# A change to a kernel

A Trainium2 kernel in raw Bass for eight cores. Each change is traced through the code before it is run; then its result is given, and at the end why.

## The inputs

From the reference program:

~~~python
kernel_name = 'mk_seq_preln_d1_jaxref_1024_6810e4'
def setup_inputs(seed: int = 0):
    np.random.seed(seed)
    _w = jnp.asarray
    def _L0_attn_setup():
        import jax, jax.numpy as jnp
        import numpy as np
        D_MODEL = 1024
        N_HEAD = 16
        HEAD_DIM = D_MODEL // N_HEAD
        LN_EPS = 1e-05
        def _split_heads(y, B, T):
            return y.reshape(B, T, N_HEAD, HEAD_DIM).transpose(1, 0, 2, 3)
        def _layernorm(y, gamma, beta):
            mu = jnp.mean(y, axis=-1, keepdims=True)
            var = jnp.mean(jnp.square(y - mu), axis=-1, keepdims=True)
            return (y - mu) * jax.lax.rsqrt(var + LN_EPS) * gamma + beta
        key = jax.random.key(seed)
        ks = jax.random.split(key, 8)
        B, T = (2, 2048)
        s = 1.0 / np.sqrt(D_MODEL)
        x = jax.random.normal(ks[0], (B, T, D_MODEL), dtype=jnp.float32)
        Wq = jax.random.uniform(ks[1], (D_MODEL, D_MODEL), jnp.float32, -s, s)
        Wk = jax.random.uniform(ks[2], (D_MODEL, D_MODEL), jnp.float32, -s, s)
        Wv = jax.random.uniform(ks[3], (D_MODEL, D_MODEL), jnp.float32, -s, s)
        Wg = jax.random.uniform(ks[4], (D_MODEL, D_MODEL), jnp.float32, -s, s)
        Wo = jax.random.uniform(ks[5], (D_MODEL, D_MODEL), jnp.float32, -s, s)
        gamma = jnp.ones((D_MODEL,), jnp.float32)
        beta = jnp.zeros((D_MODEL,), jnp.float32)
        return {'x': x, 'Wq': Wq, 'Wk': Wk, 'Wv': Wv, 'Wg': Wg, 'Wo': Wo, 'gamma': gamma, 'beta': beta}
    _L0_attn_in = _L0_attn_setup()
    def _L0_ffn_setup():
        import jax, jax.numpy as jnp
        import numpy as np
        DIM = 1024
        HIDDEN = 3072
        SCALE = 1.0 / 127.0
        def _dequant(w_int, dtype):
            return w_int.astype(dtype) * jnp.asarray(SCALE, dtype)
        key = jax.random.key(seed)
        k_x, k_g, k_u, k_d = jax.random.split(key, 4)
        x = jax.random.normal(k_x, (4, 2048, DIM), dtype=jnp.float32)
        w_gate = jax.random.randint(k_g, (HIDDEN, DIM), -127, 128, dtype=jnp.int32)
        w_up = jax.random.randint(k_u, (HIDDEN, DIM), -127, 128, dtype=jnp.int32)
        w_down = jax.random.randint(k_d, (DIM, HIDDEN), -127, 128, dtype=jnp.int32)
        return {'x': x, 'w_gate': w_gate, 'w_up': w_up, 'w_down': w_down}
    _L0_ffn_in = _L0_ffn_setup()
    _d = {
        "L0_attn_x": _L0_attn_in["x"],
        "L0_attn_Wq": _L0_attn_in["Wq"],
        "L0_attn_Wk": _L0_attn_in["Wk"],
        "L0_attn_Wv": _L0_attn_in["Wv"],
        "L0_attn_Wg": _L0_attn_in["Wg"],
        "L0_attn_Wo": _L0_attn_in["Wo"],
        "L0_attn_gamma": _L0_attn_in["gamma"],
        "L0_attn_beta": _L0_attn_in["beta"],
        "L0_ffn_w_gate": _L0_ffn_in["w_gate"],
        "L0_ffn_w_up": _L0_ffn_in["w_up"],
        "L0_ffn_w_down": _L0_ffn_in["w_down"],
    }
    _x0 = _d["L0_attn_x"]
    _d["L0_attn_x"] = jax.random.normal(jax.random.fold_in(jax.random.key(seed), 1), (1, 16384, 1024), dtype=_x0.dtype)
    del _x0
    return _d
~~~

## The kernel

This version passes the check below. Parts that the changes do not touch are left out, as marked.

~~~python
import numpy as np
import concourse.bass as bass
import concourse.mybir as mybir
from concourse.bass_utils import run_bass_kernel_spmd
F32 = mybir.dt.float32
BF16 = mybir.dt.bfloat16
I32 = mybir.dt.int32
AF = mybir.ActivationFunctionType
ALU = mybir.AluOpType
NCORES = 8
D = 1024
C = 64
TILE = 128
T_OWN = 2048
WU = 256
T_ALL = T_OWN + WU
HID = 3072
NHC = HID // TILE
SCL = 1.0 / 127.0
EPS = 1e-5
NW = 18
NT = [2, 4, 4, 4, 4]
TB = [0, 2, 6, 10, 14]
NG = 5
V_RING = 7
NS = 6
NKT = 2
F_EARLY = 6
def group_of(w):
    return 0 if w < 2 else 1 + (w - 2) // 4
def place(w):
    return w if w < 2 else (w - 2) % 4
def projections(g):
    a, n = TB[g], NT[g]
    out = []
    values = [(a + i, hf) for i in range(n) for hf in range(2)]
    for p in range(8):
        out.append(("G", g, p))
        if p not in (2, 3) or g == NG - 1:
            out += [("V", *v) for v in values[0:1]]
            del values[0:1]
        if p:
            out.append(("L", g, p - 1))
    out += [("L", g, 7), ("ec", g)]
    out += [("K", g, p) for p in range(8)]
    if g:
        out += [("Q", g, p) for p in range(8)]
    out += [("V", *v) for v in values]
    return out
def hidden_order():
    early = [(hc, t4) for h3 in range(0, F_EARLY, 3) for t4 in range(2) for hc in range(h3, h3 + 3)]
    early += [(hc, 2) for hc in range(F_EARLY)]
    late = [(hc, 3) for hc in (*range(2, F_EARLY), 0, 1)]
    rest = [(hc, t4) for hc in range(F_EARLY, NHC) for t4 in range(4)]
    return early, late, rest
def order():
    out = []
    tiles = ("G", "V", "K", "Q", "F", "KT")
    def take(queue, n):
        got = []
        while queue and n:
            got.append(queue.pop(0))
            n -= got[-1][0] in tiles
        while queue and queue[0][0] not in tiles and not n:
            got.append(queue.pop(0))
        return got
    out += [("ln1", 0), ("ln1", 1), ("warm", 30, 7), ("n1", 0), ("T", 0, -2)]
    for w in range(1, NS):
        out += [("warm", 7 if w == 1 else 5, 7), ("n1", w)]
        out += [("ln1", w + 1)] * (w + 1 < NS) + [("T", w, -2)]
    gates = [(g, p) for hf in range(2) for g in range(2) for p in range(4 * hf, 4 * hf + 4)]
    for i, u in enumerate(gates):
        out += [("G", *u)] + [("L", *gates[i - 1])] * (i > 0)
    values = [("V", w, hf) for w in range(NS) for hf in range(2)]
    out += take(values, 1) + [("L", *gates[-1]), ("ec", 0), ("ec", 1)] + take(values, 4)
    out += [("ln1", 6), ("n1", 6)] + take(values, 3) + [("ln1", 7), ("n1", 7)] + values
    out += [("K", 0, p) for p in range(8)] + [("KT", 0, -1), ("KT", 1, -1)]
    for p in range(8):
        out.append(("K", 1, p))
        if p in (0, 2):
            out.append(("T", 6 + p // 2, -2))
        elif p in (3, 5):
            out += [("ln1", 8 + p // 5), ("n1", 8 + p // 5)]
    rest = [("Q", 1, p) for p in range(8)]
    out += [("A", 0), ("vs", 2)] + take(rest, 1) + [("T", 8, -2), ("ln1", 10), ("n1", 10), ("wo",), ("xr", 2), ("xr", 3)] + take(rest, 2)
    out += [("A", 1)] + take(rest, 1) + [("KT", 2, -2)]
    for j in range(4):
        out += take(rest, 1) + [("wm", j)] * (j < 2)
    out += [("T", 9, -2), ("wm", 2), ("wm", 3)]
    early, late, last = hidden_order()
    weights = {12: (0, 1), 13: (2, 3), 14: (4, 5)}
    rows = {12: (0, 1, 2, 3), 13: (4, 5, 6, 7), 14: (8, 9)}
    for g in range(1, NG):
        if g + 1 < NG:
            queue = projections(g + 1)
            if g + 1 == NG - 1:
                queue += [("F", *early[0], "g"), ("F", *early[0], "u")]
            counts = [(3, 2, 1, 0, 2)] * 4
        else:
            queue = [("F", hc, t4, k) for hc, t4 in early[1:] for k in "gu"]
            counts = [(3, 3, 0, 0, 1)] * 4
        for i in range(4):
            w = TB[g] + i
            n = counts[i]
            out.append(("A", w))
            out += [("wgu", hc, w) for hc in weights.get(w, ())]
            out += take(queue, 1)
            if w == 2:
                out += [("wm", 4), ("wm", 5)]
            if w + 1 < NW:
                out.append(("KT", w + 1, w))
            out += take(queue, n[0] - 1)
            out.append(("B", w))
            if w == 2:
                out += [("wm", 6), ("wm", 7)]
            out += [("x2t", r) for r in rows.get(w, ())]
            out += take(queue, 1)
            out += [("Y", w, w), ("ry", w)]
            out += take(queue, 1)
            if w >= 3:
                out.append(("X2", w - 1, w))
            out += take(queue, n[1] - 2)
            if w + 9 < NW:
                out.append(("ln1", w + 9))
            out += take(queue, n[2])
            if w + 9 < NW:
                out.append(("n1", w + 9))
            out.append(("C", w))
            out += take(queue, n[3])
            out.append(("ln2", w))
            out += take(queue, 2 if w == NW - 1 else 1)
            if w + 8 < NW:
                out.append(("T", w + 8, w))
            out += take(queue, n[4] - 1)
            out.append(("n2", w))
            if w + 2 < NW:
                out.append(("xr", w + 2))
        out += queue
    out.append(("X2", NW - 1, NW - 1))
    out += [("F", hc, t4, k) for hc, t4 in late for k in "gu"]
    for i, (hc, t4) in enumerate(last):
        if t4 == 0:
            out.append(("wgu", hc))
        out += [("F", hc, t4, "g"), ("F", hc, t4, "u")]
        if t4 == 2 and hc % 2 == 0 and 3 <= hc // 2 < 11:
            out.append(("wd", hc // 2 - 3))
    out += [("rs", 0), ("rs", 1)]
    for ts in range(16):
        out += [("D", ts, 0), ("D", ts, 1)]
        if ts + 2 < 16:
            out.append(("rs", ts + 2))
    return out
class Own:
    def __init__(self, sem):
        self.n = {}
        self.last = (sem, 0)
    def saw(self, sem, n=None):
        self.n[sem.name] = n or self.n.get(sem.name, 0) + 1
        self.last = (sem, self.n[sem.name])
def build_program():
    nc = bass.Bass("TRN2", target_bir_lowering=False)
    xs = nc.dram_tensor("xs", [T_ALL, D], F32, kind="ExternalInput")
    wqT = nc.dram_tensor("wqT", [D, D], F32, kind="ExternalInput")
    wkT = nc.dram_tensor("wkT", [D, D], F32, kind="ExternalInput")
    wvT = nc.dram_tensor("wvT", [D, D], F32, kind="ExternalInput")
    wgT = nc.dram_tensor("wgT", [2 * TILE, 8 * 512], F32, kind="ExternalInput")
    woT = nc.dram_tensor("woT", [D, D], F32, kind="ExternalInput")
    gamT = nc.dram_tensor("gamT", [TILE, 8], F32, kind="ExternalInput")
    betT = nc.dram_tensor("betT", [TILE, 8], F32, kind="ExternalInput")
    wgi = nc.dram_tensor("wgi", [HID, D], I32, kind="ExternalInput")
    wui = nc.dram_tensor("wui", [HID, D], I32, kind="ExternalInput")
    wdi = nc.dram_tensor("wdi", [HID, D], I32, kind="ExternalInput")
    out = nc.dram_tensor("out", [T_OWN, D], F32, kind="ExternalOutput")
    x2d = nc.dram_tensor("x2d", [T_OWN, D], F32)
    a2d = nc.dram_tensor("a2d", [10 * TILE, D], BF16)
    tri = np.triu(np.ones((C, C), np.float32))
    maskt = nc.inline_tensor(np.tile(tri, (2, 8)), "mask_rep")
    squares = [np.eye(TILE, dtype=np.float32), np.ones((TILE, TILE), np.float32)]
    sqt = nc.inline_tensor(np.concatenate(squares, 1), "squares")
    KB = 1024
    BASE = 16512
    def at(name, cols, dtype, kb):
        return nc.alloc_sbuf_tensor_at(name, [TILE, cols], dtype, offset=int(BASE + kb * KB))
    s_wg = at("s_wg", 8 * D, BF16, 0)
    s_wk = at("s_wk", 8 * D, BF16, 16)
    s_wq = at("s_wq", 8 * D, BF16, 32)
    s_wv = at("s_wv", 8 * D, BF16, 48)
    s_wo = at("s_wo", 8 * D, BF16, 64)
    s_xT = [at(f"s_xT{i}", 4096, BF16, 80 + 8 * i) for i in range(2)]
    s_q = [at(f"s_q{i}", 4096, BF16, 96 + 8 * i) for i in range(2)]
    s_k = [at(f"s_k{i}", 4096, BF16, 112 + 8 * i) for i in range(2)]
    s_V = [at(f"s_V{i}", D, BF16, 128 + 2 * i) for i in range(V_RING)]
    s_VS = [at(f"s_VS{i}", D, BF16, 142 + 2 * i) for i in range(2)]
    s_km = [at(f"s_km{i}", D, BF16, 146 + 2 * i) for i in range(2)]
    s_x = [at(f"s_x{i}", D, F32, 150 + 4 * i) for i in range(2)]
    s_xn = [at(f"s_xn{i}", D, BF16, 158 + 2 * i) for i in range(2)]
    s_e = [at(f"s_e{i}", 512, F32, kb) for i, kb in enumerate((162, 164, 166))]
    s_S = [at(f"s_S{i}", 512, BF16, 168 + i) for i in range(2)]
    s_P = [at(f"s_P{i}", D, BF16, 170 + 2 * i) for i in range(2)]
    s_y = at("s_y", D, BF16, 174)
    s_yT = at("s_yT", D, BF16, 176)
    s_h = [at(f"s_h{i}", 512, BF16, 180 + i) for i in range(3)]
    s_ht = at("s_ht", 512, F32, 183)
    s_xr = [at(f"s_xr{i}", D, F32, 185 + 4 * i) for i in range(2)]
    s_a2 = [at(f"s_a2{i}", D, BF16, 193 + 2 * i) for i in range(2)]
    s_mask = at("s_mask", 512, BF16, 197)
    s_bw = at("s_bw", D, BF16, 198)
    s_ec = [at(f"s_ec{i}", 64, F32, 200 + 0.25 * i) for i in range(2)]
    s_c = at("s_c", 2 * TILE, BF16, 202.25)
    c_id, c_ones = s_c[:, 0:TILE], s_c[:, TILE:2 * TILE]
    s_on = at("s_on", 512, BF16, 178)
    s_eps = at("s_eps", 1, F32, 202)
    s_gam = at("s_gam", 8, F32, 201)
    s_bet = at("s_bet", 8, F32, 201.0625)
    s_st = [at(f"s_st{i}", 32, F32, 201.125 + 0.125 * i) for i in range(6)]
    s_gb = at("s_gb", D, BF16, 170)
    s_gm = at("s_gm", D, F32, 193)
    s_xs = [s_x[0], s_x[1], s_xr[0], s_xr[1], at("s_xs4", D, F32, 170), at("s_xs5", D, F32, 174)]
    s_x2T = [at(f"s_x2T{i}", 4096, BF16, kb) for i, kb in enumerate((0, 8, 48, 56))]
    s_wgu = [at(f"s_wgu{i}", 2048, BF16, kb) for i, kb in enumerate((16, 20, 24, 28, 162, 158))]
    hff_kb = [32, 36, 40, 44, 88, 92]
    hff_kb += [kb for kb in range(64, 144, 4) if kb not in hff_kb]
    s_hff = [at(f"s_hff{i}", 2048, BF16, hff_kb[i]) for i in range(NHC)]
    s_wd = at("s_wd", NHC * D, BF16, 144)
    s_x2 = [at(f"s_x2{i}", D, F32, 192 + 4 * i) for i in range(2)]
    s_act = [at(f"s_act{i}", 512, F32, 203 + 2 * i) for i in range(2)]
    s_aT = [at(f"s_aT{i}", D, BF16, 203 + 2 * i) for i in range(2)]
    p_ring = [nc.alloc_psum_tensor(f"p_r{i}", [TILE, 512], F32) for i in range(4)]
    p_b = [nc.alloc_psum_tensor(f"p_b{i}", [TILE, 512], F32) for i in range(2)]
    p_s = [nc.alloc_psum_tensor(f"p_s{i}", [TILE, 512], F32) for i in range(2)]
    S = nc.alloc_semaphore
    w_in = {n: S(f"w_{n}") for n in ("wg0", "wg1", "wk", "wv", "wq", "wo", "sq", "c")}
    x_in = [S(f"x_in{i}") for i in range(NS)]
    gm_in, bw_in = S("gm_in"), S("bw_in")
    xr_in = [S(f"xr_in{i}") for i in range(2)]
    x2_out = [S(f"x2_out{i}") for i in range(2)]
    a2_out = [S(f"a2_out{i}") for i in range(2)]
    x2t_in = [S(f"x2t_in{i}") for i in range(3)]
    wgu_in = [S(f"wgu_in{i}") for i in range(6)]
    wd_in = S("wd_in")
    rs_in = [S(f"rs_in{i}") for i in range(2)]
    o_out = [S(f"o_out{i}") for i in range(2)]
    pe_g, pe_v, pe_k, pe_q = S("pe_g"), S("pe_v"), S("pe_k"), S("pe_q")
    pe_wo, pe_qk, pe_st, pe_y = S("pe_wo"), S("pe_qk"), S("pe_st"), S("pe_y")
    pe_t, pe_kt, pe_ty, pe_t2 = S("pe_t"), S("pe_kt"), S("pe_ty"), S("pe_t2")
    pe_o, pe_f, pe_d = S("pe_o"), S("pe_f"), S("pe_d")
    a_e, a_S, a_E, a_v, a_y, a_si = S("a_e"), S("a_S"), S("a_E"), S("a_v"), S("a_y"), S("a_si")
    a_r1 = S("a_r1")
    a_xn, a_a2, a_m, a_ry = S("a_xn"), S("a_a2"), S("a_m"), S("a_ry")
    v_m, v_s1, v_k, v_q, v_ec = S("v_m"), S("v_s1"), S("v_k"), S("v_q"), S("v_ec")
    v_bw, v_wo, v_mask, v_add, v_h = S("v_bw"), S("v_wo"), S("v_mask"), S("v_add"), S("v_h")
    v_xn, v_c, v_v = S("v_xn"), S("v_c"), S("v_v")
    tx, tk, ty, t2 = S("tx"), S("tk"), S("ty"), S("t2")
    v_yv, v_gm = S("v_yv"), S("v_gm")
    v_ys, v_o, v_s2, v_hff, v_res = S("v_ys"), S("v_o"), S("v_s2"), S("v_hff"), S("v_res")
    g_vs, g_xb, g_gb = S("g_vs"), S("g_xb"), S("g_gb")
    steps = order()
    RING = {"T": 1, "KT": 1, "Y": 1, "X2": 1, "G": 1, "V": 1, "K": 1, "Q": 1, "F": 1, "D": 1, "C": 2, "wo": 2}
    p_ring = p_ring + p_b + p_s
    bank = {}
    n_ring = 0
    n_banks = 8
    for st in steps:
        if st == ("A", 0):
            n_ring, n_banks = 0, 4
        for i in range(RING.get(st[0], 0)):
            bank[(*st, i)] = n_ring % n_banks
            n_ring += 1
    f_at = {}
    for st in steps:
        if st[0] == "F" and st[3] == "g":
            f_at[st[1:3]] = len(f_at)
    n_of = {}
# ... lines 274 to 278 left out
    def decays(g):
        return 1 + max(n_of[(g, p)] for p in range(8))
    def real(w):
        return w - 2
    def by_scalar(kind, at_w):
        if at_w < 0:
            return at_w == -2
        return kind == "Y" if at_w >= TB[-1] else place(at_w) >= 2
    def values_in(e, w):
        if w < NS:
            e.wait_ge(v_v, 2 * (w + 1))
        else:
            e.wait_ge(a_v, 2 * (w - NS + 1))
    def as_turned(b):
        return p_ring[b][:].bitcast(BF16)
    def xt_of(w):
        g, wl = group_of(w), place(w)
        return s_xT[g % 2][:].rearrange("p (j q c) -> p j q c", j=8, q=4)[:, :, wl, :]
    def rows_free(e, w):
        g = group_of(w)
        if g >= 2:
            e.wait_ge(pe_v, 2 * TB[g - 1])
            e.wait_ge(pe_k, 8 * (g - 1))
            e.wait_ge(pe_q, 8 * (g - 2))
    def x2t_of(r):
        return s_x2T[r // 4][:].rearrange("p (j q c) -> p j q c", j=8, q=4)[:, :, r % 4, :]
    def st_of(w):
        return s_st[w if w < NS else w % 2]
    def wgu_of(hc):
        return (4 + hc, 1) if hc < 2 else ((hc - 2) % 4, (hc - 2) // 4 + 1)
    def rows_of(w):
        if w < NS:
            return s_xs[w], x_in[w], 16
        return s_x[w % 2], x_in[w % 2], 16 * ((w - NS) // 2 + 2)
    def centre(e, j, sem):
        for hf in range(2):
            part = s_wo[:, D * j + 512 * hf:D * j + 512 * (hf + 1)]
            e.scalar_tensor_tensor(part, part, s_gam[:, j:j + 1], s_gm[:, 512 * hf:512 * (hf + 1)],
                                   ALU.mult, ALU.subtract).then_inc(sem, 1)
    def attention_over(e):
        e.wait_ge(pe_o, 32)
        e.wait_ge(a_a2, 16)
        e.wait_ge(x2_out[0], 16 * 8)
        e.wait_ge(x2_out[1], 16 * 8)
        e.wait_ge(t2, 16)
    def tensor_program(t):
        busy = [None] * 8
        def ring(key):
            b = bank[key]
            if busy[b] is not None:
                t.wait_ge(*busy[b])
            return b
        for st in steps:
            kind = st[0]
            if kind == "warm":
                t.wait_ge(v_m, 1)
                for _ in range(st[1]):
                    t.matmul(p_ring[st[2]][:], s_h[0][:, 0:TILE], s_h[0][:], start=True, stop=True)
            elif kind == "T":
                w = st[1]
                if w == 0:
                    t.wait_ge(w_in["sq"], 16)
                t.wait_ge(*((v_xn, w + 1) if w < NS else (a_xn, w - NS + 1)))
                b = ring((*st, 0))
                for q in range(8):
# ... lines 344 to 391 left out
            elif kind == "V":
# ... lines 393 to 401 left out
                mm.then_inc(pe_v, 1)
                busy[b] = (v_v, 2 * w + hf + 1) if w < NS else (a_v, 2 * (w - NS) + hf + 1)
            elif kind in ("K", "Q"):
                g, p = st[1:]
# ... lines 406 to 531 left out
    def vector_program(v):
        own = Own(v_m)
        def moments(src, st, sem):
            for hf in range(2):
                v.bn_stats(st[:, 6 * hf:6 * hf + 6], src[:, 512 * hf:512 * (hf + 1)]).then_inc(v_m, 1)
                own.saw(v_m)
            v.wait_ge(*own.last)
            v.bn_aggr(st[:, 12:14], st[:, 0:12]).then_inc(v_m, 1)
            own.saw(v_m)
            v.wait_ge(*own.last)
            v.tensor_scalar(st[:, 15:16], st[:, 12:13], -1.0, None, ALU.mult).then_inc(sem, 1)
            own.saw(sem)
# ... lines 544 to 552 left out
        for st in steps:
            kind = st[0]
            if kind == "ln1":
                w = st[1]
                x, sem, n = rows_of(w)
                v.wait_ge(sem, n)
                if w >= NS:
                    v.wait_ge(*((v_xn, w - NS + 1) if w < NS + 2 else (a_xn, w - NS - 1)))
                moments(x, st_of(w), v_s1)
            elif kind == "n1" and st[1] < NS:
                w = st[1]
                sm = s_st[w]
                v.wait_ge(a_r1, w + 1)
                if w >= 2:
                    v.wait_ge(pe_t, w - 1)
                v.tensor_scalar(s_xn[w % 2][:], s_xs[w][:], sm[:, 12:13], sm[:, 14:15],
                                ALU.subtract, ALU.mult).then_inc(v_xn, 1)
                own.saw(v_xn)
# ... lines 571 to 601 left out
            elif kind == "L":
# ... lines 603 to 610 left out
                own.saw(v_c)
            elif kind == "V" and st[1] < NS:
                w, hf = st[1:]
                v.wait_ge(pe_v, 2 * w + hf + 1)
# ... lines 615 to 727 left out
                own.saw(v_res)
    def scalar_program(s):
        own = Own(a_m)
        def roots(sm, sem):
            s.activation(sm[:, 16:17], sm[:, 13:14], AF.Ln, bias=s_eps[:]).then_inc(a_m, 1)
            own.saw(a_m)
            s.wait_ge(*own.last)
            s.activation(sm[:, 14:15], sm[:, 16:17], AF.Exp, scale=-0.5).then_inc(sem, 1)
            own.saw(sem)
        def normed(dst, src, sm, free, sem):
            roots(sm, a_m)
            s.wait_ge(*own.last)
            s.activation(sm[:, 17:18], sm[:, 15:16], AF.Copy, scale=sm[:, 14:15]).then_inc(a_m, 1)
            own.saw(a_m)
            s.wait_ge(*own.last)
            if free is not None:
                s.wait_ge(*free)
            s.activation(dst[:], src[:], AF.Identity, scale=sm[:, 14:15], bias=sm[:, 17:18]).then_inc(sem, 1)
            own.saw(sem)
        s.wait_ge(v_m, 2)
        s.activation(s_st[5][:, 16:17], s_eps[:], AF.Ln).then_inc(a_m, 1)
        own.saw(a_m)
        for st in steps:
            kind = st[0]
            if kind == "G":
                n = n_of[st[1:]]
                nt = NT[st[1]] * TILE
                s.wait_ge(pe_g, n + 1)
                if n >= 3:
                    s.wait_ge(a_E, 2 * (n - 2))
                s.activation(s_e[n % 3][:, 0:nt], p_ring[bank[(*st, 0)]][:, 0:nt], AF.Exp, scale=-1.0).then_inc(a_e, 1)
                s.wait_ge(a_e, n + 1)
                if n >= 2:
                    s.wait_ge(v_c, n - 1)
                s.activation(s_S[n % 2][:, 0:nt], s_e[n % 3][:, 0:nt], AF.Ln, bias=1.0).then_inc(a_S, 1)
            elif kind == "ln1" and st[1] < NS:
                w = st[1]
                s.wait_ge(v_s1, w + 1)
                roots(s_st[w], a_r1)
            elif kind == "n1" and st[1] >= NS:
                w = st[1]
                s.wait_ge(v_s1, w + 1)
                normed(s_xn[w % 2], s_x[w % 2], s_st[w % 2], (pe_t, w - 1), a_xn)
            elif kind == "ry":
                r = st[1] - 2
                s.wait_ge(v_yv, r + 1)
                roots(s_st[2 + r % 2], a_ry)
            elif kind == "n2":
                w = st[1]
                r = w - 2
                s.wait_ge(v_s2, r + 1)
                if r < 2:
                    free = (v_wo, 16)
                else:
                    free = (pe_t2, r - 1)
                normed(s_a2[w % 2], s_xr[w % 2], s_st[4 + w % 2], free, a_a2)
            elif kind == "L":
                g, p = st[1:]
                n = n_of[(g, p)]
                nt = NT[g] * TILE
                s.wait_ge(v_c, n + 1)
                if g >= 2 and p == 0:
                    if g > 2:
                        s.wait_ge(pe_y, real(TB[g - 1]))
                    else:
                        s.wait_ge(pe_st, 4)
                cum = s_e[n % 3][:, 0:nt]
                s.activation(s_q[g % 2][:, 512 * p:512 * p + nt], cum, AF.Exp, scale=-1.0).then_inc(a_E, 1)
                s.activation(s_k[g % 2][:].rearrange("p (w q t) -> p w q t", q=8, t=TILE)[:, 0:NT[g], p, :],
                             cum.rearrange("p (w t) -> p w t", t=TILE), AF.Exp, scale=1.0).then_inc(a_E, 1)
            elif kind == "V" and st[1] >= NS:
                w, hf = st[1:]
                s.wait_ge(pe_v, 2 * w + hf + 1)
                if w >= V_RING and hf == 0:
                    s.wait_ge(pe_st, 2 * (w - V_RING + 1))
                    if w - V_RING >= 2:
                        s.wait_ge(pe_y, real(w - V_RING) + 1)
                        s.wait_ge(g_vs, 2 * (real(w - V_RING) + 1))
                s.activation(s_V[w % V_RING][:, 512 * hf:512 * (hf + 1)], p_ring[bank[(*st, 0)]][:],
                             AF.Copy).then_inc(a_v, 1)
            elif kind == "B":
                w = st[1]
                r = w - 2
                if r:
                    s.wait_ge(pe_ty, r)
                s.wait_ge(pe_y, r + 1)
                for hp in range(2):
                    s.activation(s_y[:].rearrange("p (q e o) -> p q e o", q=8, o=C)[:, :, hp, :],
                                 p_b[hp][:].rearrange("p (q o) -> p q o", o=C), AF.Copy).then_inc(a_y, 1)
            elif kind == "T" and by_scalar(*st[::2]):
                w = st[1]
                s.wait_ge(pe_t, w + 1)
                rows_free(s, w)
                s.activation(xt_of(w), as_turned(bank[(*st, 0)]).rearrange("p (j c) -> p j c", j=8),
                                 AF.Copy).then_inc(tx, 1)
            elif kind == "KT" and by_scalar(*st[::2]):
                w = st[1]
                s.wait_ge(pe_kt, w + 1)
                if w >= 2:
                    s.wait_ge(pe_st, 2 * (w - 1))
                s.activation(s_km[w % 2][:], as_turned(bank[(*st, 0)]), AF.Copy).then_inc(tk, 1)
            elif kind == "Y" and by_scalar(*st[::2]):
                r = st[1] - 2
                s.wait_ge(pe_ty, r + 1)
                if r:
                    s.wait_ge(pe_o, 2 * r)
                s.activation(s_yT[:], as_turned(bank[(*st, 0)]), AF.Copy).then_inc(ty, 1)
            elif kind == "X2" and by_scalar(*st[::2]):
                r = st[1] - 2
                s.wait_ge(pe_t2, r + 1)
                if r < 10:
                    if r >= 2:
                        s.wait_ge(a2_out[r % 2], 16 * (r // 2))
                    s.activation(s_aT[r % 2][:], as_turned(bank[(*st, 0)]), AF.Copy).then_inc(t2, 1)
                else:
                    s.wait_ge(pe_v, 2 * NW)
                    s.activation(x2t_of(r), as_turned(bank[(*st, 0)]).rearrange("p (j c) -> p j c", j=8),
                                 AF.Copy).then_inc(t2, 1)
            elif kind == "F" and st[3] == "g":
                hc, t4 = st[1:3]
                i = f_at[(hc, t4)]
                s.wait_ge(pe_f, 2 * i + 1)
                if i == 0:
                    s.wait_ge(a2_out[0], 16 * 5)
                    s.wait_ge(a2_out[1], 16 * 5)
                if i >= 2:
                    s.wait_ge(v_hff, i - 1)
                s.activation(s_act[i % 2][:], p_ring[bank[(*st, 0)]][:], AF.Silu, scale=SCL).then_inc(a_si, 1)
    def sync_program(sy):
        def load_x(w):
            x, sem, n = rows_of(w)
            if w >= NS:
                sy.wait_ge(*((v_xn, w - NS + 1) if w < NS + 2 else (a_xn, w - NS - 1)))
            sy.dma_start(out=x[:], in_=xs.ap()[TILE * w:TILE * (w + 1), :]).then_inc(sem, 16)
        load_x(0)
        load_x(1)
        for st in steps:
            kind = st[0]
            if kind == "n1" and NS - 2 <= st[1] < NS:
                sy.wait_ge(v_xn, st[1] + 1)
                load_x(st[1] + 2)
            elif kind == "n1" and st[1] >= NS:
                w = st[1]
                if w + 2 < NW:
                    load_x(w + 2)
            elif kind == "wo":
                sy.wait_ge(v_gm, 2)
                sy.dma_start(out=s_gm[64:128, :], in_=s_gm[0:64, :]).then_inc(gm_in, 16)
                sy.wait_ge(v_bw, 2)
                sy.dma_start(out=s_bw[0:64, :], in_=s_bw[64:128, :]).then_inc(bw_in, 16)
            elif kind == "xr":
                w = st[1]
                r = w - 2
                if r < 2:
                    sy.wait_ge(v_xn, w + 1)
                else:
                    sy.wait_ge(x2_out[w % 2], 16 * (r // 2))
                    sy.wait_ge(a_a2, r - 1)
                sy.dma_start(out=s_xr[w % 2][:], in_=xs.ap()[TILE * w:TILE * (w + 1), :]).then_inc(xr_in[w % 2], 16)
            elif kind == "ln2":
                w = st[1]
                r = w - 2
                sy.wait_ge(v_o, 2 * (r + 1))
                sy.dma_start(out=x2d.ap()[TILE * r:TILE * (r + 1), :], in_=s_xr[w % 2][:]).then_inc(x2_out[w % 2], 16)
            elif kind == "X2" and st[1] < 12:
                r = st[1] - 2
                sy.wait_ge(t2, r + 1)
                sy.dma_start(out=a2d.ap()[TILE * r:TILE * (r + 1), :], in_=s_aT[r % 2][:]).then_inc(a2_out[r % 2], 16)
            elif kind == "x2t":
                r = st[1]
                if r < 8:
                    sy.wait_ge(pe_g, 8 * NG)
                else:
                    sy.wait_ge(pe_v, 2 * NW)
                sy.wait_ge(a2_out[r % 2], 16 * (r // 2 + 1))
                sy.dma_start(out=x2t_of(r), in_=a2d.ap()[TILE * r:TILE * (r + 1), :].rearrange(
                    "p (j c) -> p j c", j=8)).then_inc(x2t_in[r // 4], 16)
            elif kind == "rs":
                ts = st[1]
                if ts == 0:
                    attention_over(sy)
                if ts >= 2:
                    sy.wait_ge(o_out[ts % 2], 16 * (ts // 2))
                sy.dma_start(out=s_x2[ts % 2][:], in_=x2d.ap()[TILE * ts:TILE * (ts + 1), :]).then_inc(rs_in[ts % 2], 16)
            elif kind == "D" and st[1] == 15:
                ts, hf = st[1:]
                sy.wait_ge(v_res, 2 * ts + hf + 1)
                sy.dma_start(out=out.ap()[TILE * ts:TILE * (ts + 1), 512 * hf:512 * (hf + 1)],
                             in_=s_x2[ts % 2][:, 512 * hf:512 * (hf + 1)]).then_inc(o_out[ts % 2], 16)
            elif kind == "D" and st[2] == 1:
                ts = st[1]
                sy.wait_ge(v_res, 2 * (ts + 1))
                sy.dma_start(out=out.ap()[TILE * ts:TILE * (ts + 1), :], in_=s_x2[ts % 2][:]).then_inc(o_out[ts % 2], 16)
        sy.wait_ge(o_out[0], 16 * 8)
        sy.wait_ge(o_out[1], 16 * 9)
    def gpsimd_program(g_):
        def load_w(s_w, w, sem):
            g_.dma_start(out=s_w[:].rearrange("p (i e) -> p i e", i=8),
                         in_=w.ap().rearrange("(i p) e -> p i e", p=TILE)).then_inc(sem, 16)
        g_.dma_start(out=s_c[:], in_=sqt.ap()).then_inc(w_in["sq"], 16)
        for w in range(2, NS):
            g_.dma_start(out=s_xs[w][:], in_=xs.ap()[TILE * w:TILE * (w + 1), :]).then_inc(x_in[w], 16)
        for hf in range(2):
            g_.dma_start(out=s_wg[:, 4096 * hf:4096 * (hf + 1)],
                         in_=wgT.ap()[TILE * hf:TILE * (hf + 1), :]).then_inc(w_in[f"wg{hf}"], 16)
        g_.dma_start(out=s_mask[:], in_=maskt.ap()).then_inc(w_in["c"], 16)
        g_.dma_start(out=s_gam[:], in_=gamT.ap()).then_inc(w_in["c"], 16)
        g_.dma_start(out=s_bet[:], in_=betT.ap()).then_inc(w_in["c"], 16)
        load_w(s_wv, wvT, w_in["wv"])
        load_w(s_wk, wkT, w_in["wk"])
        load_w(s_wq, wqT, w_in["wq"])
        load_w(s_wo, woT, w_in["wo"])
        own = Own(g_vs)
        def swap_v(w):
            r = w - 2
            values_in(g_, w)
            if r >= 2:
                g_.wait_ge(pe_y, r - 1)
            for par in range(2):
                if own.last[1]:
                    g_.wait_ge(*own.last)
                g_.tensor_copy(s_VS[w % 2][64 * par:64 * (par + 1), :],
                               s_V[w % V_RING][64 * (1 - par):64 * (2 - par), :]).then_inc(g_vs, 1)
                own.saw(g_vs)
        g_.wait_ge(w_in["c"], 16 * 3)
        g_.wait_ge(w_in["sq"], 16)
        g_.wait_ge(v_xn, NS - 1)
        for j in range(8):
            for i, (col, sc) in enumerate(((s_gam, 1.0 / D), (s_bet, 1.0))):
                at_b = TILE * j + 64 * i
                ins = g_.tensor_scalar(s_gb[:, at_b:at_b + 64], c_ones[:, 0:64], col[:, j:j + 1], sc,
                                       ALU.mult, ALU.mult)
        ins.then_inc(g_gb, 1)
        own.saw(g_gb)
        for st in steps:
            kind = st[0]
            if kind == "vs":
                swap_v(st[1])
            elif kind == "A" and 2 <= st[1] < NW - 1:
                swap_v(st[1] + 1)
            elif kind == "xr":
                w = st[1]
                r = w - 2
                g_.wait_ge(xr_in[w % 2], 16 * (r // 2 + 1))
                if r == 0:
                    g_.wait_ge(bw_in, 16)
                if own.last[1]:
                    g_.wait_ge(*own.last)
                g_.tensor_tensor(s_xr[w % 2][:], s_xr[w % 2][:], s_bw[:], ALU.add).then_inc(g_xb, 1)
                own.saw(g_xb)
            elif kind == "wgu":
                hc = st[1]
                slot = wgu_of(hc)[0]
                if hc < F_EARLY:
                    g_.wait_ge(pe_ty, st[2] - 1)
                if hc == 0:
                    g_.wait_ge(pe_g, 8 * NG)
                    g_.wait_ge(a_E, 16 * NG)
                elif hc == 2:
                    g_.wait_ge(pe_k, 8 * NG)
                elif hc >= F_EARLY:
                    g_.wait_ge(pe_f, 2 * (max(f_at[(hc - 4, t4)] for t4 in range(4)) + 1))
                for at_w, w in ((0, wgi), (D, wui)):
                    g_.dma_start(out=s_wgu[slot][:, at_w:at_w + D],
                                 in_=w.ap()[TILE * hc:TILE * (hc + 1), :]).then_inc(wgu_in[slot], 16)
            elif kind == "wd":
                i = st[1]
                if i == 0:
                    attention_over(g_)
                g_.dma_start(
                    out=s_wd[:, 3 * D * i:3 * D * (i + 1)].rearrange("p (hc d) -> p hc d", hc=3),
                    in_=wdi.ap()[3 * TILE * i:3 * TILE * (i + 1), :].rearrange(
                        "(hc p) d -> p hc d", p=TILE)).then_inc(wd_in, 16)
    with nc.Block() as block:
        @block.tensor
        def _(t):
            tensor_program(t)
        @block.vector
        def _(v):
            vector_program(v)
        @block.scalar
        def _(s):
            scalar_program(s)
        @block.sync
        def _(sy):
            sync_program(sy)
        @block.gpsimd
        def _(g_):
            gpsimd_program(g_)
    return nc
def _shard_inputs(inputs):
    x = np.asarray(inputs["L0_attn_x"], np.float32).reshape(16384, D)
    wqT = np.ascontiguousarray(np.asarray(inputs["L0_attn_Wq"], np.float32).T)
    wkT = np.ascontiguousarray(np.asarray(inputs["L0_attn_Wk"], np.float32).T)
    wvT = np.ascontiguousarray(np.asarray(inputs["L0_attn_Wv"], np.float32).T)
    wgT = np.asarray(inputs["L0_attn_Wg"], np.float32).T.reshape(8, TILE, 2, 512)
    wgT = np.ascontiguousarray(wgT.transpose(2, 1, 0, 3)).reshape(2 * TILE, 8 * 512)
    woT = np.ascontiguousarray(np.asarray(inputs["L0_attn_Wo"], np.float32).T)
    gamT = np.ascontiguousarray(
        np.asarray(inputs["L0_attn_gamma"], np.float32).reshape(8, TILE).T)
    betT = np.ascontiguousarray(
        np.asarray(inputs["L0_attn_beta"], np.float32).reshape(8, TILE).T)
    wgi, wui = (
        np.ascontiguousarray(np.asarray(inputs[f"L0_ffn_w_{n}"], np.int32).reshape(NHC, TILE, 8, TILE)
                             .transpose(0, 3, 2, 1)).reshape(HID, D) for n in ("gate", "up"))
    wdi = np.ascontiguousarray(np.asarray(inputs["L0_ffn_w_down"], np.int32).T)
    in_maps = []
    for c in range(NCORES):
        lo = c * T_OWN
        if c == 0:
            xsl = np.concatenate([np.zeros((WU, D), np.float32), x[0:T_OWN]], 0)
        else:
            xsl = np.ascontiguousarray(x[lo - WU:lo + T_OWN])
        in_maps.append(dict(xs=xsl, wqT=wqT, wkT=wkT, wvT=wvT, wgT=wgT, woT=woT,
                            gamT=gamT, betT=betT, wgi=wgi, wui=wui, wdi=wdi))
    return in_maps
def kernel(**inputs):
    in_maps = _shard_inputs(inputs)
    nc = build_program()
    res = run_bass_kernel_spmd(nc, in_maps, core_ids=list(range(NCORES)))
    outs = [np.asarray(res.results[c]["out"]) for c in range(NCORES)]
    full = np.concatenate(outs, axis=0).reshape(1, 16384, D)
    return full.astype(np.float32)
~~~

## The check

Each version is built for the chip and then run in the instruction-level simulator with its race detector on. The run must end, and the outputs must be finite and agree with the reference within bounds. A version can fail by a data race, a semaphore race, a deadlock, NaN or inf, wrong values, a read of memory that it has not written, or a refusal by the build. The simulator fills memory that was never written with NaN and refuses most reads of bytes that still belong to an earlier tile.

## Change 1, to the kernel above

~~~diff
--- before.py
+++ after.py
@@ -65,12 +65,14 @@
             got.append(queue.pop(0))
         return got
     out += [("ln1", 0), ("ln1", 1), ("warm", 30, 7), ("n1", 0), ("T", 0, -2)]
-    for w in range(1, NS):
-        out += [("warm", 7 if w == 1 else 5, 7), ("n1", w)]
-        out += [("ln1", w + 1)] * (w + 1 < NS) + [("T", w, -2)]
-    gates = [(g, p) for hf in range(2) for g in range(2) for p in range(4 * hf, 4 * hf + 4)]
-    for i, u in enumerate(gates):
-        out += [("G", *u)] + [("L", *gates[i - 1])] * (i > 0)
+    out += [("warm", 7, 7), ("n1", 1), ("T", 1, -2), ("warm", 4, 7)]
+    gates = [(0, p) for p in range(4)]
+    gates += [(1, p) for p in range(4)] + [(0, p) for p in range(4, 8)] + [(1, p) for p in range(4, 8)]
+    out += [("G", 0, 0), ("G", 0, 1), ("L", 0, 0), ("ln1", 2), ("G", 0, 2), ("L", 0, 1), ("n1", 2)]
+    out += [("ln1", 3), ("G", 0, 3), ("L", 0, 2), ("T", 2, -2), ("n1", 3), ("ln1", 4), ("warm", 5, 7)]
+    out += [("T", 3, -2), ("n1", 4), ("ln1", 5), ("T", 4, -2), ("n1", 5), ("T", 5, -2)]
+    for i in range(4, 16):
+        out += [("G", *gates[i]), ("L", *gates[i - 1])]
     values = [("V", w, hf) for w in range(NS) for hf in range(2)]
     out += take(values, 1) + [("L", *gates[-1]), ("ec", 0), ("ec", 1)] + take(values, 4)
     out += [("ln1", 6), ("n1", 6)] + take(values, 3) + [("ln1", 7), ("n1", 7)] + values
@@ -925,11 +927,11 @@
             g_.dma_start(out=s_w[:].rearrange("p (i e) -> p i e", i=8),
                          in_=w.ap().rearrange("(i p) e -> p i e", p=TILE)).then_inc(sem, 16)
         g_.dma_start(out=s_c[:], in_=sqt.ap()).then_inc(w_in["sq"], 16)
-        for w in range(2, NS):
-            g_.dma_start(out=s_xs[w][:], in_=xs.ap()[TILE * w:TILE * (w + 1), :]).then_inc(x_in[w], 16)
         for hf in range(2):
             g_.dma_start(out=s_wg[:, 4096 * hf:4096 * (hf + 1)],
                          in_=wgT.ap()[TILE * hf:TILE * (hf + 1), :]).then_inc(w_in[f"wg{hf}"], 16)
+            for w in range(2, NS if hf == 0 else 2):
+                g_.dma_start(out=s_xs[w][:], in_=xs.ap()[TILE * w:TILE * (w + 1), :]).then_inc(x_in[w], 16)
         g_.dma_start(out=s_mask[:], in_=maskt.ap()).then_inc(w_in["c"], 16)
         g_.dma_start(out=s_gam[:], in_=gamT.ap()).then_inc(w_in["c"], 16)
         g_.dma_start(out=s_bet[:], in_=betT.ap()).then_inc(w_in["c"], 16)
~~~

### Trace

1. The diff, in its order.
 - Hunk 1a: in `order()`, the loop that emitted warm, n1, ln1 and T for tiles 1 to 5 is gone. Explicit lists replace it, placing `("G", 0, 0..3)` and `("L", 0, 0..2)` among them. It touches the PSUM rotation, bank 7 (warm), `s_e`, `s_S`, `s_xn`, `s_q`, `s_k` and the counts v_s1, a_r1, v_xn, pe_t, tx, pe_g, a_e, a_S, v_c, a_E.
 - Hunk 1b: `gates` is built by hand, and its loop covers i = 4..15 only.
 - Hunk 2: gpsimd issues the `wg0` DMA before x tiles 2..5, and `wg1` after them.

2. Completeness of the list. Old `gates`: (0,0..3), (1,0..3), (0,4..7), (1,4..7). New: the same sixteen in the same sequence. G emitted by hand: (0,0), (0,1), (0,2), (0,3); the loop gives gates[4..15]. L by hand: (0,0), (0,1), (0,2); the loop gives gates[3] to gates[14], and the kept line `("L", *gates[-1])` gives (1,7). Sixteen each, none twice. ln1 runs 0,1,2,3,4,5; n1 runs 0..5; T runs 0..5. Every count keyed on tile number or G number keeps its meaning. The code forming `n_of` is left out; for a numbering by G order the values are unchanged.

3. PSUM rotation before `("A", 0)`, with eight banks. T0 takes 0, T1 1, G00 2, G01 3, G02 4, G03 5, T2 6, T3 7, T4 0, T5 1, then G(1,0) 2, G(1,1) 3, G(1,2) 4, G(1,3) 5, G(0,4) 6, G(0,5) 7, G(0,6) 0, G(0,7) 1, G(1,4) 2 and on. The total is still 22, so the first V starts on the same bank as before. Reuse goes through `if busy[b] is not None: t.wait_ge(*busy[b])`.

4. Could a warm matmul write a bank that holds live data? Every warm names `p_ring[7]` and waits only v_m, not `busy`. Bank 7's first ring user is now T3. The order is `("T", 2, -2), ("n1", 3), ("ln1", 4), ("warm", 5, 7)` and then `("T", 3, -2)`: the last warm precedes T3 on the same engine. The Trainium skill's TensorE page says MATMULs start and complete in program order, so no warm lands on T3's result, and no other engine reads bank 7 before T3. The new `("warm", 4, 7)` sits earlier still. Its operand `s_h[0]`, at 180 KB, overlaps none of the x tiles, which end at 178.

5. Can G of group 0 run with only tiles 0 and 1 turned? `NT[0]` is 2, so group 0 uses tiles 0 and 1, held in `s_xT[0]`; T0 and T1 precede G00. Tile 2 has group 1 and writes `s_xT[1]`, so its evacuation between G03 and G(1,0) does not touch what group 0 reads. The wait tensor makes before G is left out; a wait on group 0's own two tiles is met by tx = 2. A wait on all six would hang, but nothing printed shows one.

6. Three in-order engines now interleave ln1, n1, G, L and T, so is there a cycle?
 - Vector: ln1 0, ln1 1, n1 0, n1 1, L00, ln1 2, L01, n1 2, ln1 3, L02, n1 3, ln1 4, n1 4, ln1 5, n1 5, L03.
 - Scalar: ln1 0, ln1 1, T0, T1, G00, G01, L00, ln1 2, G02, L01, ln1 3, G03, L02, T2, ln1 4, T3, ln1 5, T4, T5, G(1,0), L03. T falls to scalar because `return at_w == -2` is true.
 - Tensor: T0, T1, G00..G03, T2, T3, T4, T5, G(1,0).
 
 Start: n1 1 needs a_r1 = 2, which scalar gives before T0. Scalar L00 needs v_c = 1; vector's L00 needs G00's result, already issued by scalar. The vector L body is left out, but its v_c count pairs with scalar's waits. Scalar ln1 2 needs v_s1 = 3, which vector gives right after L00 once x_in[2] arrives.

7. Middle of the same chain. Scalar G02 (n = 2) waits `v_c` ≥ 1: met. Vector L01 follows ln1 2 and needs only G01, done. Vector n1 2 needs a_r1 = 3, from scalar ln1 2, and pe_t ≥ 1, from T0. Scalar ln1 3 needs v_s1 = 4; vector reaches it after n1 2. Scalar G03 (n = 3) waits a_E ≥ 2, from its own L00, and v_c ≥ 2, from L01. Scalar L02 needs v_c = 3; vector L02 follows ln1 3 and needs G02. T2 needs pe_t = 3; tensor T2 needs v_xn = 3, from n1 2. None waits on a later step.

8. End of the chain. Vector n1 3 needs a_r1 = 4 and pe_t ≥ 2: both earlier. Scalar ln1 4 needs v_s1 = 5: vector gives it after n1 3. Tensor T3 needs v_xn = 4. Vector n1 4 needs a_r1 = 5 and pe_t ≥ 3, T2. Scalar ln1 5 comes after T3 and needs v_s1 = 6; vector's ln1 5 follows n1 4, which does not need T3. Vector n1 5 needs a_r1 = 6 and pe_t ≥ 4, T3. T4 reuses bank 0, freed by scalar's T0. G(1,0), n = 4, needs a_E ≥ 4 (L01) and v_c ≥ 3 (L02). Scalar L03 needs v_c = 4, which vector reaches after n1 5. The chain runs through.

9. Do early `s_e` and `s_S` writes hit x tiles still waiting to be normed? `s_e` spans 162 to 168 and `s_S` 168 to 170; `s_xs4` starts at 170 and `s_xs5` covers 174 to 178; tiles 2 and 3 sit at 185 to 193. `s_q[0]` at 96 and `s_k[0]` at 112, written by the early L, meet no load. Reuse of `s_e[0]` at n = 3 is covered by a_E ≥ 2 and of `s_S[0]` at n = 2 by `s.wait_ge(v_c, n - 1)`. Disjoint or ordered.

10. `s_xn[w % 2]` is rewritten at n1 w only after pe_t ≥ w − 1, i.e. after T of w − 2. gpsimd writes `s_gb` at 170 (over `s_xs4`) after `v_xn` ≥ 5, the count n1 4 gives. Sync reloads `s_x[0]` after v_xn ≥ 5 as well. These counts are unchanged.

11. Statistics. Vector's interposed L changes `own.last`, but `moments` calls `own.saw` after each of its writes before waiting, and n1 reads `sm` behind a_r1, which follows v_s1. On scalar, `roots` waits its own a_m after its Ln. Each semaphore here has one incrementing engine in this phase, so exact waits cannot be met by another's increment.

12. Hunk 2: `range(2, NS if hf == 0 else 2)` gives 2..5 at hf = 0 and nothing at hf = 1, so each tile loads once to its own `x_in[w]`, and each half of wg to its own semaphore. No wait stands before these issues, so reordering cannot block. The destinations are disjoint and fresh. Vector's L may read constants loaded or filled in left-out lines; the `c` loads depend on nothing.

13. Weighing: no cycle, overlap or count error appears. The riskiest new access is T3 taking bank 7 just after warm matmuls; it closes by the list order `("warm", 5, 7)` before `("T", 3, -2)` on one in-order engine. What remains open is the left-out wait before G and the vector L body. The forecast is a pass.

Verdict before the run: it passes the check (chance of passing: 88 in 100).

### Result

The version passed the check. It also gave the right result on a Trainium2 chip.

## Why change 1 passed

A near version failed with a data race:

~~~text
PsumBankConflict: PSUM bank conflict (core 0): Activation READ(p_s1) and the earlier PE WRITE(p_s1) both use PSUM bank 7, partitions 0-31, and nothing orders them: the earlier instruction is PE instruction #115 and engine Activation is only synchronized with PE instructions through #110.
Prior Instruction I-278 :  PE Matmult out=[dt.float32@p_s1_set:[[512, 128], [1, 512]]] in=[dt.bfloat16@s_h0_78_set:[[512, 128], [1, 512]], dt.bfloat16@s_h0_78_set:[[512, 128], [1, 128]]] start_tensor_calc=True stop_tensor_calc=True tile_size=(128, 128) tile_position=(0, 0) 
[cut]
~~~

From that version to this one:

~~~diff
--- before.py
+++ after.py
@@ -71,5 +71,5 @@
     out += [("G", 0, 0), ("G", 0, 1), ("L", 0, 0), ("ln1", 2), ("G", 0, 2), ("L", 0, 1), ("n1", 2)]
     out += [("ln1", 3), ("G", 0, 3), ("L", 0, 2), ("T", 2, -2), ("n1", 3), ("ln1", 4), ("warm", 5, 7)]
-    out += [("T", 3, -2), ("n1", 4), ("ln1", 5), ("warm", 5, 7), ("T", 4, -2), ("n1", 5), ("warm", 5, 7), ("T", 5, -2)]
+    out += [("T", 3, -2), ("n1", 4), ("ln1", 5), ("T", 4, -2), ("n1", 5), ("T", 5, -2)]
     for i in range(4, 16):
         out += [("G", *gates[i]), ("L", *gates[i - 1])]
~~~

Bank 7 is where it could most easily have broken. Warm matmuls write `p_ring[st[2]][:]` with index 7 after only `t.wait_ge(v_m, 1)`; they never consult `busy`. Counting the rotation from T0 on bank 0, G(0,0) to G(0,3) take 2 to 5, T2 takes 6 and T3 takes 7. T3's result stays in bank 7 until scalar copies it out with `s.activation(xt_of(w), as_turned(bank[(*st, 0)])...`, so no warm may follow T3 until that read is ordered.

In this version the last warm, `("warm", 5, 7)` after `("ln1", 4)`, stands before `("T", 3, -2)` on the tensor engine. Scalar's `s.wait_ge(pe_t, w + 1)` for T3 therefore covers every earlier bank-7 write. The next ring user of bank 7, G(0,5), goes through `t.wait_ge(*busy[b])`.

The near version kept `("warm", 5, 7)` before T4 and before T5. The message shows just that: an Activation READ of p_s1, bank 7, against a PE Matmult whose inputs are both `s_h0`, the warm operands, with Activation synchronized with PE only through #110 while the write is #115. It does not name the step, but the code does. T3's copy is Activation's only read of bank 7 before G(0,5), and its wait on pe_t reaches no further than T3. #115 lies five PE instructions past #110, the length of one warm, so the write belongs to the five warms after T3. Deleting both warms is the whole difference. In the kernel before the change, T0 to T5 took banks 0 to 5, so its warms met no live T result.

The trace in hindsight. The forecast was right. Step 4 decided it: it found bank 7's first ring user, T3, from step 3's rotation and closed the risk by list order, which is the line the near version breaks. One remark in step 4 is false: the x tiles do not end at 178 KB, since tiles 2 and 3 sit at 185 to 193 in `s_xr`, as step 9 says. `s_h[0]` at 180 to 181 lies between the two ranges, so its conclusion of no overlap stands. Steps 5, 6 and 12 leaned on left-out lines: the tensor wait before G, and the vector L body. The pass settles both for the simulator run: the interleaved chain of steps 6 to 8 ends, and no wait before a G of group 0 needs all six tiles. The step 13 doubt about them is closed. The chip run also gave the right result.

To carry over. When a reordering shifts a rotating PSUM assignment, recount which step now lands on any bank that dummy matmuls write without the ring's wait, and check that none of them follows that step before its reader is ordered.
